# A change to a kernel

A Trainium2 kernel in raw Bass for eight cores. Each change is traced through the code before it is run; then its result is given, and at the end why.

## The inputs

From the reference program:

~~~python
kernel_name = 'mk_prb_d1_jaxref_2048_e792ce'
def setup_inputs(seed: int = 0):
    np.random.seed(seed)
    _w = jnp.asarray
    def _L0_attn_setup():
        import jax, jax.numpy as jnp
        import numpy as np
        BSZ, T, D, N, R = (2, 2048, 2048, 16, 128)
        key = jax.random.key(seed)
        ks = jax.random.split(key, 5)
        x = jax.random.normal(ks[0], (BSZ, T, D), dtype=jnp.float32)
        W_xproj = jax.random.normal(ks[1], (R + 2 * N, D), dtype=jnp.float32) * 0.02
        W_dt = jax.random.normal(ks[2], (D, R), dtype=jnp.float32) * 0.02
        b_dt = jnp.exp(jax.random.uniform(ks[3], (D,), minval=np.log(0.001), maxval=np.log(0.1)).astype(jnp.float32))
        A_log = jax.random.normal(ks[4], (D, N), dtype=jnp.float32) * 0.01
        D_param = jnp.ones((D,), dtype=jnp.float32)
        return {'x': x, 'W_xproj': W_xproj, 'W_dt': W_dt, 'b_dt': b_dt, 'A_log': A_log, 'D_param': D_param}
    _L0_attn_in = _L0_attn_setup()
    def _L0_ffn_setup():
        import jax, jax.numpy as jnp
        import numpy as np
        @jax.custom_vjp
        def ste_sign(x):
            return jnp.sign(x)
        def _ste_fwd(x):
            return (jnp.sign(x), None)
        def _ste_bwd(_, g):
            return (g,)
        ste_sign.defvjp(_ste_fwd, _ste_bwd)
        D_MODEL = 2048
        D_HIDDEN = 8192
        key = jax.random.key(seed)
        k_x, k_up, k_dn = jax.random.split(key, 3)
        x = jax.random.normal(k_x, (2, 2048, D_MODEL), dtype=jnp.float32)
        up_weight = jax.random.normal(k_up, (D_HIDDEN, D_MODEL), dtype=jnp.float32) * 0.02
        down_weight = jax.random.normal(k_dn, (D_MODEL, D_HIDDEN), dtype=jnp.float32) * 0.02
        up_scale = jnp.ones((D_HIDDEN,), dtype=jnp.float32)
        down_scale = jnp.ones((D_MODEL,), dtype=jnp.float32)
        output_scale = jnp.ones((1,), dtype=jnp.float32)
        return {'x': x, 'up_weight': up_weight, 'down_weight': down_weight, 'up_scale': up_scale, 'down_scale': down_scale, 'output_scale': output_scale}
    _L0_ffn_in = _L0_ffn_setup()
    _d = {
        "L0_attn_x": _L0_attn_in["x"],
        "L0_attn_W_xproj": _L0_attn_in["W_xproj"],
        "L0_attn_W_dt": _L0_attn_in["W_dt"],
        "L0_attn_b_dt": _L0_attn_in["b_dt"],
        "L0_attn_A_log": _L0_attn_in["A_log"],
        "L0_attn_D_param": _L0_attn_in["D_param"],
        "L0_ffn_up_weight": _L0_ffn_in["up_weight"],
        "L0_ffn_down_weight": _L0_ffn_in["down_weight"],
        "L0_ffn_up_scale": _L0_ffn_in["up_scale"],
        "L0_ffn_down_scale": _L0_ffn_in["down_scale"],
        "L0_ffn_output_scale": _L0_ffn_in["output_scale"],
    }
    _x0 = _d["L0_attn_x"]
    _d["L0_attn_x"] = jax.random.normal(jax.random.fold_in(jax.random.key(seed), 1), (16, 2048, 2048), dtype=_x0.dtype)
    del _x0
    return _d
~~~

## The kernel

This version passes the check below. Parts that the changes do not touch are left out, as marked.

~~~python
import numpy as np
import ml_dtypes
from contextlib import ExitStack
import concourse.bass as bass
import concourse.mybir as mybir
from concourse.bass_utils import run_bass_kernel_spmd
F32 = mybir.dt.float32
BF16 = mybir.dt.bfloat16
FP8 = mybir.dt.float8e4
AF = mybir.ActivationFunctionType
ALU = mybir.AluOpType
AX = mybir.AxisListType
B_CORE = 2
T = 2048
D = 2048
N = 16
HID = 8192
TT = 512
NT = (B_CORE * T) // TT
SEQ = T // TT
NDC = D // 128
NJ = HID // 128
UPT = NJ + 64
STEPS = NT * NDC
NPOS = STEPS * N
NP = NPOS // 2
PPS = N // 2
NU = NT * UPT
LB = 3
NFB = 3
NWR = 4
NLD = 3
GAP0 = 2.45
SA = NDC + 4
GAP = (NPOS + 12 - UPT * GAP0) / (NU - UPT)
H_LO = -60
H_HI = 2 * NPOS + 160
def unit_pos(m):
    return GAP0 * min(m, UPT) + GAP * max(m - UPT, 0)
def half(pos):
    return max(H_LO, int(np.floor(2 * pos + 1e-6)))
def by_half(positions):
    out = {}
    for i, pos in enumerate(positions):
        out.setdefault(half(pos), []).append(i)
    return out
def is_up(m):
    return m % UPT < NJ
def is_last_down(m):
    return m % UPT >= NJ and (m % UPT - NJ) % 4 == 3
def f_step(m):
    return (m // UPT) * NDC + (m % UPT - NJ) // 4
def bank_uses():
    out, n = [], -1
    for m in range(NU):
        if is_up(m) or (m % UPT - NJ) % 4 == 0:
            n += 1
        out.append(n)
    return out
def f_positions():
    out, pos = [], -100
    for m in range(NU):
        if is_last_down(m):
            pos = max(unit_pos(m) + 6, pos + 3)
            out.append(pos)
    return out
def ln_spots(k):
    return [256 * (k - 1) + 96 + 16 * a + b for a in range(8) for b in (7, 11)]
def plan_loads():
    jobs = []
    for k in range(1, NT):
        for i in range(8):
            jobs.append((256 * (k - 1) + 30 + 6 * i, "stat", k, i))
        for j in range(8):
            jobs.append((ln_spots(k)[2 * j] - 2, "norm", k, j))
    for m in range(UPT):
        for hf in range(2):
            jobs.append((unit_pos(m) - 1, "sign", m, hf))
    jobs.sort(key=lambda j: j[0])
    free = [-1000] * NLD + [-1000] * 3 + [-190] * 4 + [unit_pos(NJ) + 1] * 4
    until = ([1e9] * NLD + [unit_pos(4 * q - 2) for q in (5, 6, 7)]
             + [unit_pos(4 * q - 2) for q in (12, 13, 14, 15)] + [unit_pos(UPT) - 8] * 4)
    turns = [0] * len(free)
    rows = []
    for pos, kind, a, b in jobs:
        e = min((e for e in range(len(free)) if pos < until[e]), key=lambda e: free[e])
        rows.append((kind, a, b, e, turns[e], free[e] + 1, pos))
        turns[e] += 1
        free[e] = pos
    return rows, turns
def carries(k):
    return k % SEQ != SEQ - 1
def carried_steps(s):
    k = s // NDC
    return NDC * (k - k // SEQ - 1) + s % NDC + 1
def in_bank(P):
    return P < SA * PPS and P % PPS in (2, 3, 4)
def st_no(P):
    k = P // 128
    n = 128 * (k - k // SEQ) + P % 128 + 1
    return n - sum(in_bank(i) for i in range(min(P + 1, SA * PPS)))
def first_no(s, n):
    q = carried_steps(s)
    before = (q - 1) + (q - 1 + NDC - 1) // NDC
    return before + 1 + (n >= N // 2 and s % NDC == 0)
def build_nc():
    nc = bass.Bass("TRN2", target_bir_lowering=False, dynamic_dma_scratch_size=4096)
    def dram(name, shape, dt, kind):
        return nc.dram_tensor(name, shape, dt, kind=kind).ap()
# ... lines 110 to 114 left out
    dpar_d = dram("dpar", [128, NDC], F32, "ExternalInput")
    usc_d = dram("usc", [128, NJ], F32, "ExternalInput")
    dsc_d = dram("dsc", [128, NDC], F32, "ExternalInput")
    osc_d = dram("osc", [128, 1], F32, "ExternalInput")
    w_d = dram("w", [UPT, 128, 2048], F32, "ExternalInput")
    idb_d = dram("identb", [128, 128], BF16, "ExternalInput")
    cv_d = dram("cvals", [128, 5], F32, "ExternalInput")
    xt_d = dram("xt", [D, B_CORE * T], F32, "ExternalInput")
    out_d = dram("out", [D, B_CORE * T], F32, "ExternalOutput")
    scr_w = dram("scr_w", [UPT, 128, 2048], FP8, "Internal")
    scr_x = dram("scr_x", [NT, 4, 128, NDC * 128], BF16, "Internal")
    scr_y = dram("scr_y", [D, B_CORE * T], F32, "Internal")
    scr_bc = dram("scr_bc", [NT, 32 * TT], BF16, "Internal")
    stk = ExitStack()
    def sb(name, shape, dt):
        return stk.enter_context(nc.sbuf_tensor(name, shape, dt))
    def pst(name, shape, dt):
        return stk.enter_context(nc.psum_tensor(name, shape, dt))
    def sem(name):
        return stk.enter_context(nc.semaphore(name))
    with stk:
        xn = sb("xn", [128, NDC * TT], BF16)
        xs = sb("xs", [128, NDC * 128], BF16)
        bct = sb("bct", [128, 32 * TT], BF16)
        hid = sb("hid", [128, NJ * TT], BF16)
        w_t = sb("w_t", [128, 2 * 2048], F32)
        acc = sb("acc", [128, 2 * 2048], F32)
# ... lines 142 to 144 left out
        xc = sb("xc", [128, 2 * TT], BF16)
        ld = sb("ld", [128, NLD * 1024], F32)
        xnt = sb("xnt", [128, 2 * 512], BF16)
        xq = sb("xq", [128, 3 * TT], F32)
# ... lines 149 to 159 left out
        dpar_sb = sb("dpar_sb", [128, NDC], F32)
        usc_sb = sb("usc_sb", [128, NJ], F32)
        dsos = sb("dsos", [128, NDC], F32)
        osc_sb = sb("osc_sb", [128, 1], F32)
        cv_sb = sb("cv_sb", [128, 5], F32)
# ... lines 165 to 171 left out
        hidf = hid[:, :].bitcast(F32)
        xnf = xn[:, :].bitcast(F32)
        wx_f, wdt_f = hidf[:, 0:2560], hidf[:, 2560:4608]
        xn_v = xn[:, :].rearrange("p (s c t) -> p s c t", s=4, c=NDC)
        bc0 = zf[0:32, 0:256].bitcast(BF16)
        rows, turns = plan_loads()
        NPL = len(turns)
        place = ([ld[:, i * 1024:(i + 1) * 1024] for i in range(NLD)]
                 + [hidf[:, q * 1024:(q + 1) * 1024] for q in (5, 6, 7, 12, 13, 14, 15)]
                 + [xnf[:, q * 1024:(q + 1) * 1024] for q in range(4)])
        loads_at = by_half([r[5] for r in rows])
        uses_at = by_half([r[6] for r in rows])
        units_at = by_half([unit_pos(m) for m in range(NU)])
        evac_at = by_half([unit_pos(m) + 2.9 for m in range(NU)])
        turn = bank_uses()
        f_pos = f_positions()
        o_add_at = by_half(f_pos)
        y_load_at = by_half([max(p - 8, 16 * s + 34) for s, p in enumerate(f_pos)])
        o_store_at = by_half([p + 2 for p in f_pos])
        w_store_at = by_half([unit_pos(m) + 0.6 for m in range(UPT)])
        w_load_at = by_half([unit_pos(m + UPT - NWR) + 2.1 for m in range(NU - UPT)])
        xn_load_at = by_half([max(unit_pos((k - 1) * UPT + NJ) + 1, 256 * (k - 1) + 224)
                              if k > 1 else unit_pos(UPT) - 7 for k in range(1, NT)])
        s_x0 = [sem(f"s_x0{i}") for i in range(4)]
        s_cst = sem("s_cst")
        s_ld = [sem(f"s_ld{i}") for i in range(NPL)]
        s_wl = [sem(f"s_wl{i}") for i in range(NWR)]
        s_ws = [sem(f"s_ws{i}") for i in range(NWR)]
        s_xss, s_bs, s_xn = sem("s_xss"), sem("s_bs"), sem("s_xn")
        s_xc = [sem("s_xc0"), sem("s_xc1")]
        s_bct = [sem(f"s_bct{i}") for i in range(6)]
        s_xt = [sem("s_xt0"), sem("s_xt1"), sem("s_xt2")]
        s_ys = [sem("s_ys0"), sem("s_ys1"), sem("s_ys2")]
        s_os = [sem("s_os0"), sem("s_os1")]
        s_zf = [sem("s_zf0"), sem("s_zf1")]
        s_dpair = [sem("s_dpair0"), sem("s_dpair1")]
        s_dadd = [None, sem("s_dadd1"), sem("s_dadd2")]
        s_xT, s_prj, s_dmm, s_mm = sem("s_xT"), sem("s_prj"), sem("s_dmm"), sem("s_mm")
        s_junk, s_xnt, s_dr0 = sem("s_junk"), sem("s_xnt"), sem("s_dr0")
# ... lines 211 to 217 left out
        s_scan, s_w, s_prod = sem("s_scan"), sem("s_w"), sem("s_prod")
# ... lines 219 to 221 left out
        s_wcast, s_lnsum, s_lnvar, s_lnnmr = (sem("s_wcast"), sem("s_lnsum"), sem("s_lnvar"),
                                              sem("s_lnnmr"))
        s_u, s_Bu, s_padd, s_fold = sem("s_u"), sem("s_Bu"), sem("s_padd"), sem("s_fold")
        s_y1, s_y = sem("s_y1"), sem("s_y")
        def x0(ts):
            return hidf[:, 8192 + ts * 2048:8192 + (ts + 1) * 2048]
        def wslot(m):
            return wr[:, (m % NWR) * 2048:(m % NWR + 1) * 2048]
        def dslot(s):
            return delta[:, (s % 2) * TT:(s % 2 + 1) * TT]
        def xslot(s):
            return xc[:, (s % 2) * TT:(s % 2 + 1) * TT]
        def uslot(s):
            return u_t[:, (s % 2) * TT:(s % 2 + 1) * TT]
        def tslot(s):
            return xq[:, (s % 3) * TT:(s % 3 + 1) * TT]
        def zslot(s):
            return zf[:, (s % 2) * TT:(s % 2 + 1) * TT]
        def aslot(s):
            return acc[:, (s % 2) * 2048:(s % 2 + 1) * 2048]
        def gslot(s, i):
            return w_t[:, ((3 * s + i) % 2) * 2048:((3 * s + i) % 2 + 1) * 2048]
        def pair_bank(P):
            return ps_h[:, (P % 2) * 1024:(P % 2 + 1) * 1024]
        def by_state(t):
            return t.rearrange("p (n t) -> p n t", n=2)
        def rows_of(t, s):
            k, c = divmod(s, NDC)
            return t[c * 128:(c + 1) * 128, k * TT:(k + 1) * TT]
        def blocks(t):
            return t.rearrange("p (b c) -> p b c", b=4)
        def group_free(G):
            s, i = divmod(G, 3)
            if s < SA:
                return s_padd, 3 * s + 2 * i - 1
            return s_dadd[i], 16 * (s - SA + 1)
        def used(row):
            kind, a, i = row[:3]
            if kind == "stat":
                return s_junk, 8 + 16 * (a - 1) + 2 * i + 2
            if kind == "norm":
                return s_xnt, 16 * a + 2 * i + 2
            return s_sg, 2 * a + i + 1
        def last_used(e):
            return used([r for r in rows if r[3] == e][-1])
        before = {(r[3], r[4] + 1): used(r) for r in rows}
# ... lines 268 to 273 left out
        def tensor_program():
# ... lines 275 to 300 left out
            for h in range(H_LO, H_HI):
# ... lines 302 to 337 left out
                for m in units_at.get(h, ()):
# ... lines 339 to 341 left out
                    else:
                        pe.wait_ge(s_wl[m % NWR], 16 * ((m - UPT) // NWR + 1))
                    q = (j - NJ) % 4
                    if j < NJ or q == 0:
# ... lines 346 to 353 left out
                    if j == 0 and k:
                        pe.wait_ge(s_xn, 64 * k)
                    if NJ <= j < NJ + 4:
                        pe.wait_ge(s_relu, NJ * k + 16 * q + 16)
                    b = turn[m] % NFB
                    for i in range(16):
# ... lines 360 to 366 left out
        def scalar_program():
# ... lines 368 to 377 left out
            def mean_square(k):
                act.wait_ge(s_lnsum, k + 1)
                act.mul(ln[:, 24:28], ln[:, 20:24], -1.0 / D).then_inc(s_lnm, 1)
                act.mul(ln[:, 28:32], ln[:, 16:20], 1.0 / D).then_inc(s_lnm, 1)
                act.wait_ge(s_lnm, 2 * k + 2)
                act.activation(ln[:, 32:36], ln[:, 24:28], AF.Square).then_inc(s_lnm2, 1)
            def rstd(k):
                act.wait_ge(s_lnvar, k + 1)
                act.activation(ln[:, 40:44], ln[:, 36:40], AF.Ln,
                               bias=cv_sb[:, 0:1]).then_inc(s_lnl, 1)
                act.wait_ge(s_lnl, k + 1)
                act.activation(ln[:, 44:48], ln[:, 40:44], AF.Exp,
                               scale=cv_sb[:, 1:2]).then_inc(s_lnrstd, 1)
# ... lines 391 to 404 left out
            for i in range(16):
# ... lines 406 to 410 left out
                               scale=ln[:, 44 + ts:45 + ts],
                               bias=ln[:, 48 + ts:49 + ts]).then_inc(s_xnt, 1)
                if i == 1:
                    act.activation(negA[:, :], negA[:, :], AF.Exp).then_inc(s_negA, 1)
                    act.wait_ge(s_negA, 1)
                    act.mul(negA[:, :], negA[:, :], cv_sb[:, 2:3]).then_inc(s_negA, 1)
                    act.mul(dsos[:, :], dsos[:, :], osc_sb[:, 0:1]).then_inc(s_ds, 1)
                    act.wait_ge(s_negA, 2)
                    act.wait_ge(s_ds, 1)
            act.wait_ge(s_prj, 2)
            act.copy(dr[:, 0:TT], ps_f[:, 0:512]).then_inc(s_dr0, 1)
            for h in range(H_LO, H_HI):
                s, o = divmod(h + 33, 32)
                if o == 0 and 0 <= s < STEPS:
                    c = s % NDC
                    act.wait_ge(s_dmm, s + 1)
                    if s >= 2:
                        act.wait_ge(s_u, s - 1)
                        act.wait_ge(s_dA, 3 * PPS * (s - 1))
                    act.activation(dslot(s), ps_m[:, :], AF.Exp,
                                   bias=bdt_sb[:, c:c + 1]).then_inc(s_sp, 1)
                    act.wait_ge(s_sp, s + 1)
                    act.activation(dslot(s), dslot(s), AF.Ln, bias=1.0).then_inc(s_delta, 1)
                    if s // NDC % SEQ:
                        act.wait_ge(s_delta, s + 1)
# ... lines 436 to 438 left out
                k, o = h // 512 + 1, h % 512 - 192
                if 1 <= k < NT and o == -32:
                    mean_square(k)
                if 1 <= k < NT and o == -24:
                    rstd(k)
                if 1 <= k < NT and 0 <= o < 256 and o % 32 in (18, 26):
                    i = o // 32 * 2 + (o % 32 == 26)
                    ts, g = divmod(i, 4)
                    act.wait_ge(s_xT, 16 * k + i + 1)
                    if g == 0 and (k > 1 or ts):
                        act.wait_ge(s_xss, 16 * (4 * k + ts))
                        act.wait_ge(s_prj, 2 + 4 * (k - 1) + ts)
                    act.copy(xs[:, g * 512:(g + 1) * 512], ps_tr[:, 0:512]).then_inc(s_xs, 1)
                if 1 <= k < NT and 0 <= o < 256 and o % 64 == 61:
                    ts = o // 64
                    act.wait_ge(s_prj, 2 + 4 * (k - 1) + ts + 1)
                    if ts == 0 and k > 1:
                        act.wait_ge(s_dmm, NDC * (k - 1))
                    if k > 1 or ts:
                        act.wait_ge(s_bs, 16 * (1 + 4 * (k - 1) + ts))
                    at = (k % 2) * TT + ts * 128
                    act.copy(dr[:, at:at + 128], ps_m[:, 0:128]).then_inc(s_drbc, 1)
                    act.copy(bc[:, :], ps_m[0:32, 128:256]).then_inc(s_drbc, 1)
                for r in uses_at.get(h, ()):
# ... lines 463 to 474 left out
                    elif kind == "norm":
# ... lines 476 to 479 left out
                        for e in range(2):
                            if i:
                                act.wait_ge(s_xT, 16 * a + 2 * i + e - 1)
                            act.activation(xnt[:, e * 512:(e + 1) * 512],
                                           buf[:, e * 512:(e + 1) * 512], AF.Identity,
                                           scale=ln[:, 44 + ts:45 + ts],
                                           bias=ln[:, 48 + ts:49 + ts]).then_inc(s_xnt, 1)
                    else:
                        if i == 0 and a >= NWR:
                            act.wait_ge(s_mm, a - NWR + 1)
# ... lines 490 to 492 left out
                for back, half in ((14, 0), (-2, 1)):
                    s, o = divmod(h + back, 32)
                    if o == 0 and 0 <= s < STEPS and s // NDC % SEQ:
                        k, c = divmod(s, NDC)
                        if half and c:
                            continue
                        lo, hi = (half * N // 2, (half + 1) * N // 2) if c == 0 else (0, N)
                        act.wait_ge(s_u, s + 1)
                        if c == 0:
# ... lines 502 to 516 left out
                if o == 0 and 0 <= P < NP:
                    s, j = divmod(P, PPS)
                    if j == 0:
                        act.wait_ge(s_delta, s + 1)
                    for e in range(2):
                        col = 2 * P % (NDC * N) + e
                        act.activation(pair_bank(P)[:, e * TT + 1:(e + 1) * TT],
                                       dslot(s)[:, 1:TT], AF.Exp,
                                       scale=negA[:, col:col + 1]).then_inc(s_dA, 1)
                    act.copy(by_state(pair_bank(P))[:, :, 0], cv_sb[:, 3:5]).then_inc(s_dA, 1)
                    if s // NDC % SEQ:
                        k, c = divmod(s, NDC)
                        if j in (0, 4):
                            act.wait_ge(s_first, first_no(s, 2 * j))
                        f = (s % 2) * N + 2 * j
                        act.copy(by_state(Bu[:, P % LB * 1024:(P % LB + 1) * 1024])[:, :, 0],
                                 dA0[:, f:f + 2]).then_inc(s_put, 1)
                s, o = divmod(h - 1, 32)
                if o == 0 and 0 <= s < STEPS:
                    c = s % NDC
                    act.wait_ge(s_sp, min(s + 2, STEPS))
                    act.wait_ge(s_xc[s % 2], 16 * (s // 2 + 1))
                    act.activation(ps_m[:, :], xslot(s), AF.Identity,
                                   scale=dpar_sb[:, c:c + 1]).then_inc(s_dx, 1)
                for m in evac_at.get(h, ()):
                    j = m % UPT
                    b = turn[m] % NFB
                    if is_up(m):
                        act.wait_ge(s_mm, m + 1)
                        if m == 0:
# ... lines 547 to 549 left out
                        if m in (20, 24, 28):
                            act.wait_ge(*last_used(m // 4 - 2))
                        if m in (48, 52, 56, 60):
                            act.wait_ge(*last_used(m // 4 - 6))
                        act.activation(hid[:, j * TT:(j + 1) * TT],
                                       ps_f[:, b * 512:(b + 1) * 512], AF.Relu,
                                       scale=usc_sb[:, j:j + 1]).then_inc(s_relu, 1)
        def vector_program():
# ... lines 558 to 565 left out
            for i in range(16):
                ts, g = divmod(i, 4)
                dve.wait_ge(s_xT, i + 1)
                dve.tensor_copy(xn[:, ts * 2048 + g * 512:ts * 2048 + (g + 1) * 512],
                                ps_trs[i % 2][:, 0:512]).then_inc(s_ev0, 1)
            dve.wait_ge(s_prj, 1)
            dve.tensor_copy(bc0, ps_f[0:32, 512:1024]).then_inc(s_bc0, 1)
            for h in range(H_LO, H_HI):
                P, o = divmod(h, 4)
                if o == 0 and 0 <= P < NP:
                    s, j = divmod(P, PPS)
                    k, c = divmod(s, NDC)
                    b = P % LB
                    dve.wait_ge(s_dA, 3 * P + 3)
                    dve.wait_ge(s_Bu, P + 1)
                    if k % SEQ:
                        dve.wait_ge(s_put, PPS * (carried_steps(s) - 1) + j + 1)
                    bank = pair_bank(P)
                    dve.tensor_tensor_scan(bank, bank, Bu[:, b * 1024:(b + 1) * 1024], 0.0,
                                           ALU.mult, ALU.add).then_inc(s_scan, 1)
                    half = aslot(s)[:, j % 2 * 1024:(j % 2 + 1) * 1024]
                    if j < 2:
                        to = half
                        if j == 0 and s >= 2:
                            dve.wait_ge(s_y, s - 1)
                    elif in_bank(P):
                        to = bank
                    else:
                        i = j // 2 - 1
                        to = gslot(s, i)[:, j % 2 * 1024:(j % 2 + 1) * 1024]
                        if s < SA:
                            if j == 5 and s:
                                dve.wait_ge(*group_free(3 * s - 1))
                        elif (3 * s + i - 2) % 3 == 0 and 3 * s + i - 2 >= 3 * SA:
                            dve.wait_ge(s_dpair[j % 2], 16 * (s - SA + 1))
                        elif j % 2 == 0:
                            dve.wait_ge(*group_free(3 * s + i - 2))
                    if c == 0 and j in (0, 1, 4):
                        if k == 0:
                            dve.wait_ge(s_bct[{0: 1, 1: 3, 4: 5}[j]], 16)
                        elif j != 1:
                            dve.wait_ge(s_bct[{0: 1, 4: 3}[j]], 16 * (k + 1))
                    dve.wait_ge(s_scan, P + 1)
                    of_c = bct[:, (16 + 2 * j) * TT:(18 + 2 * j) * TT]
                    if in_bank(P):
                        col = 2 * P % (NDC * N)
                        n = 3 * s + j - 1
                        dve.tensor_copy(st[:, col:col + 2],
                                        by_state(bank)[:, :, TT - 1]).then_inc(s_st0, 1)
                        dve.wait_ge(s_st0, n)
                        dve.tensor_tensor(to, bank, of_c, ALU.mult).then_inc(s_prod, 1)
                        dve.wait_ge(s_prod, n)
                        dve.wait_ge(s_w, P - 1)
                        dve.tensor_tensor(half, bank, half, ALU.add).then_inc(s_w, 1)
                    else:
                        dve.tensor_tensor(to, bank, of_c, ALU.mult).then_inc(s_w, 1)
                for s in o_add_at.get(h, ()):
                    c = s % NDC
                    m = s // NDC * UPT + NJ + 4 * c + 3
                    b = turn[m] % NFB
                    dve.wait_ge(s_mm, m + 1)
                    dve.wait_ge(s_zf[s % 2], 16 * (s // 2 + 1))
                    if s == 0:
                        dve.wait_ge(s_ds, 1)
                    dve.scalar_tensor_tensor(zslot(s), ps_f[:, b * 512:(b + 1) * 512],
                                             dsos[:, c:c + 1], zslot(s),
                                             ALU.mult, ALU.add).then_inc(s_oadd, 1)
                s, o = divmod(h - 6, 32)
                if o == 0 and 0 <= s < STEPS:
                    dve.wait_ge(s_dx, s + 1)
                    dve.wait_ge(s_xt[s % 3], 16 * (s // 3 + 1))
                    dve.tensor_tensor(tslot(s), ps_m[:, :], tslot(s), ALU.add).then_inc(s_t, 1)
        def gpsimd_program():
            pool = nc.gpsimd
            def sums(k):
                pool.wait_ge(s_junk, 8 + 16 * k)
                if k == 0:
                    pool.wait_ge(s_sum0, 8)
                a = ln[:, 0:16].rearrange("p (c h) -> p c h", h=2)
                pool.tensor_tensor(ln[:, 16:24], a[:, :, 0], a[:, :, 1],
                                   ALU.add).then_inc(s_lnsum, 1)
            def variance(k):
                pool.wait_ge(s_lnm2, k + 1)
                pool.tensor_tensor(ln[:, 36:40], ln[:, 28:32], ln[:, 32:36],
                                   ALU.subtract).then_inc(s_lnvar, 1)
            def shift(k):
                pool.wait_ge(s_lnrstd, k + 1)
                pool.tensor_tensor(ln[:, 48:52], ln[:, 24:28], ln[:, 44:48],
                                   ALU.mult).then_inc(s_lnnmr, 1)
# ... lines 655 to 660 left out
            for h in range(H_LO, H_HI):
                k, o = h // 512 + 1, h % 512
                if 1 <= k < NT and o == 156:
                    sums(k)
                if 1 <= k < NT and o == 164:
                    variance(k)
                if 1 <= k < NT and o == 172:
                    shift(k)
                s, o = divmod(h + 17, 32)
                if o == 0 and 0 <= s < STEPS:
                    pool.wait_ge(s_delta, s + 1)
                    pool.wait_ge(s_xc[s % 2], 16 * (s // 2 + 1))
                    if s >= 2:
                        pool.wait_ge(s_Bu, PPS * (s - 1))
                        if (s - 2) // NDC % SEQ:
                            pool.wait_ge(s_q0, first_no(s - 2, N - 1))
                    pool.tensor_tensor(uslot(s), dslot(s), xslot(s), ALU.mult).then_inc(s_u, 1)
                    if s // NDC % SEQ:
# ... lines 679 to 681 left out
                        pool.wait_ge(s_dA0, q)
                        pool.wait_ge(s_st, st_no(PPS * (s - NDC) + 7))
                        if s < NDC + SA:
                            pool.wait_ge(s_st0, 3 * (s - NDC) + 3)
                        pool.tensor_tensor(d0, d0, st[:, c * N:(c + 1) * N],
                                           ALU.mult).then_inc(s_cp, 1)
                for back, half in ((11, 0), (-5, 1)):
                    s, o = divmod(h + back, 32)
                    if o == 0 and 0 <= s < STEPS and s // NDC % SEQ:
                        k, c = divmod(s, NDC)
                        if half and c:
                            continue
                        lo, hi = (half * N // 2, (half + 1) * N // 2) if c == 0 else (0, N)
                        b = (s % 2) * N
                        pool.wait_ge(s_cp, carried_steps(s))
# ... lines 697 to 700 left out
                if o == 0 and 0 <= P < NP:
                    s, j = divmod(P, PPS)
                    k, c = divmod(s, NDC)
                    if j == 0:
                        pool.wait_ge(s_u, s + 1)
                    if c == 0 and j in (0, 1, 4):
                        if k == 0:
                            pool.wait_ge(s_bct[{0: 0, 1: 2, 4: 4}[j]], 16)
                        elif j != 1:
                            pool.wait_ge(s_bct[{0: 0, 4: 2}[j]], 16 * (k + 1))
                    if P >= LB:
                        pool.wait_ge(s_scan, P - LB + 1)
                    b = P % LB
                    t0 = 1 if k % SEQ else 0
                    pool.tensor_tensor(
                        by_state(Bu[:, b * 1024:(b + 1) * 1024])[:, :, t0:TT],
                        uslot(s)[:, t0:TT].unsqueeze(1).to_broadcast([128, 2, TT - t0]),
                        by_state(bct[:, 2 * j * TT:(2 * j + 2) * TT])[:, :, t0:TT],
                        ALU.mult).then_inc(s_Bu, 1)
                P, o = divmod(h - 1, 4)
                s, j = divmod(P, PPS)
                if o == 0 and 0 <= s < SA and j >= 5:
                    half = aslot(s)[:, j % 2 * 1024:(j % 2 + 1) * 1024]
                    pool.wait_ge(s_w, P + 1)
                    if j == 7:
                        pool.wait_ge(s_padd, 3 * s + 1)
                    pool.tensor_tensor(half, half,
                                       gslot(s, j // 2 - 1)[:, j % 2 * 1024:(j % 2 + 1) * 1024],
                                       ALU.add).then_inc(s_padd, 1)
                for at, e in ((9, 0), (13, 1)):
                    s, o = divmod(h - at, 32)
                    if o == 0 and SA <= s < STEPS:
                        pool.wait_ge(s_w, 8 * s + 3 + e)
                        pool.dma_start(aslot(s)[:, e * 1024:(e + 1) * 1024],
                                       gslot(s, 0)[:, e * 1024:(e + 1) * 1024],
                                       accum_op=ALU.add).then_inc(s_dpair[e], 16)
                s, o = divmod(h - 25, 32)
                if o == 0 and SA <= s < STEPS:
                    pool.wait_ge(s_w, 8 * s + 6)
                    for e in range(2):
                        pool.wait_ge(s_dpair[e], 16 * (s - SA + 1))
                    pool.dma_start(aslot(s), gslot(s, 1), accum_op=ALU.add).then_inc(s_dadd[1], 16)
                s, o = divmod(h - 37, 32)
                if o == 0 and SA <= s < STEPS:
                    pool.wait_ge(s_w, 8 * s + 8)
                    pool.wait_ge(s_dadd[1], 16 * (s - SA + 1))
                    pool.dma_start(aslot(s), gslot(s, 2), accum_op=ALU.add).then_inc(s_dadd[2], 16)
                s, o = divmod(h - 49, 32)
                if o == 0 and 0 <= s < STEPS:
                    a = aslot(s)
                    if s < SA:
                        pool.wait_ge(s_padd, 3 * s + 3)
                    else:
                        pool.wait_ge(s_dadd[2], 16 * (s - SA + 1))
                    pool.tensor_tensor(a[:, 0:1024], a[:, 0:1024], a[:, 1024:2048],
                                       ALU.add).then_inc(s_fold, 1)
                s, o = divmod(h - 53, 32)
                if o == 0 and 0 <= s < STEPS:
                    pool.wait_ge(s_fold, s + 1)
                    pool.wait_ge(s_t, s + 1)
                    pool.tensor_tensor(tslot(s), tslot(s), aslot(s)[:, 0:TT],
                                       ALU.add).then_inc(s_y1, 1)
                s, o = divmod(h - 57, 32)
                if o == 0 and 0 <= s < STEPS:
                    pool.wait_ge(s_y1, s + 1)
                    pool.tensor_tensor(tslot(s), tslot(s), aslot(s)[:, TT:2 * TT],
                                       ALU.add).then_inc(s_y, 1)
        def sync_program():
            sp = nc.sync
            for ts in range(4):
                sp.dma_start(x0(ts), x_d[ts * 128:(ts + 1) * 128, :]).then_inc(s_x0[ts], 16)
            def load_row(r):
                kind, a, i, e, t = rows[r][:5]
                if t:
                    sp.wait_ge(*before[e, t])
                elif e >= NLD + 7:
                    sp.wait_ge(s_mm, NJ)
                elif e >= NLD + 3:
                    sp.wait_ge(s_xnt, 16)
                    sp.wait_ge(s_sum0, 8)
                if kind == "sign":
                    of = w_d[a, :, i * 1024:(i + 1) * 1024]
                else:
                    row = a * TT + (i // 2) * 128
                    of = x_d[row:row + 128, (i % 2) * 1024:(i % 2 + 1) * 1024]
# ... lines 786 to 789 left out
            for ts in range(4):
                sp.wait_ge(s_ev0, 4 * ts + 4)
                sp.dma_start(scr_x[0, ts], xn[:, ts * 2048:(ts + 1) * 2048]).then_inc(s_xss, 16)
            sp.wait_ge(s_bc0, 1)
            sp.dma_start(scr_bc[0].rearrange("(r t) -> r t", r=32), bc0).then_inc(s_bs, 16)
            def load_bct(k, lo, hi, i):
                sp.dma_start(bct[:, lo * TT:hi * TT],
                             scr_bc[k, lo * TT:hi * TT].partition_broadcast(128)
                             ).then_inc(s_bct[i], 16)
            for h in range(H_LO, H_HI):
# ... lines 800 to 802 left out
                s, o = divmod(h + 34, 32)
                if o == 0 and 0 <= s < STEPS:
                    k, c = divmod(s, NDC)
                    if c == 0:
                        sp.wait_ge(s_xss, 64 * (k + 1))
                    if s >= 2:
                        sp.wait_ge(s_dx, s - 1)
                        sp.wait_ge(s_u, s - 1)
                    sp.dma_start(blocks(xslot(s)),
                                 scr_x[k, :, :, c * 128:(c + 1) * 128].rearrange(
                                     "b p t -> p b t")).then_inc(s_xc[s % 2], 16)
                if h == -48:
# ... lines 815 to 819 left out
                o = h - 512 * k
                if 1 <= k < NT and o == -30:
                    sp.wait_ge(s_bs, 16 * (1 + 4 * k))
                    sp.wait_ge(s_Bu, 128 * k - 4)
                    if (k - 1) % SEQ:
                        sp.wait_ge(s_q0, first_no(NDC * k - 1, N - 1))
                    load_bct(k, 0, 8, 0)
                if 1 <= k < NT and o == -17:
                    sp.wait_ge(s_w, 128 * k - 4)
                    load_bct(k, 16, 24, 1)
                if 1 <= k < NT and o == -13:
                    sp.wait_ge(s_Bu, 128 * k)
                    load_bct(k, 8, 16, 2)
                if 1 <= k < NT and o == 0:
                    sp.wait_ge(s_w, 128 * k)
                    load_bct(k, 24, 32, 3)
                for m in w_store_at.get(h, ()):
                    sp.wait_ge(s_sg, 2 * m + 2)
                    sp.dma_start(scr_w[m], wslot(m)).then_inc(s_ws[m % NWR], 16)
                k, o = h // 512 + 1, h % 512 - 192
                if 1 <= k < NT and 0 <= o < 256 and o % 64 == 58:
                    ts = o // 64
                    sp.wait_ge(s_xs, 16 * (k - 1) + 4 * ts + 4)
                    sp.dma_start(scr_x[k, ts], xs[:, :]).then_inc(s_xss, 16)
                if 1 <= k < NT and 0 <= o < 256 and o % 64 == 62:
                    ts = o // 64
                    sp.wait_ge(s_drbc, 8 * (k - 1) + 2 * ts + 2)
                    sp.dma_start(scr_bc[k].rearrange("(r t) -> r t", r=32)[
                        :, ts * 128:(ts + 1) * 128], bc[:, :]).then_inc(s_bs, 16)
                for i in xn_load_at.get(h, ()):
                    k = i + 1
                    sp.wait_ge(s_mm, (k - 1) * UPT + NJ)
                    sp.wait_ge(s_xss, 64 * (k + 1))
                    if k == 1:
                        for e in range(NLD + 7, NLD + 11):
                            if turns[e]:
                                sp.wait_ge(*last_used(e))
                    for ts in range(4):
                        sp.dma_start(xn[:, ts * 2048:(ts + 1) * 2048],
                                     scr_x[k, ts]).then_inc(s_xn, 16)
                for i in w_load_at.get(h, ()):
                    m = i + UPT
                    sp.wait_ge(s_mm, m - NWR + 1)
                    if i < NWR:
                        sp.wait_ge(s_ws[m % NWR], 16 * (UPT // NWR))
                    sp.dma_start(wslot(m), scr_w[m % UPT]).then_inc(s_wl[m % NWR], 16)
                s, o = divmod(h + 8, 32)
                if o == 0 and 0 <= s < STEPS:
                    if s >= 3:
                        sp.wait_ge(s_ys[s % 3], 16 * (s // 3))
                    sp.dma_start(tslot(s), rows_of(xt_d, s)).then_inc(s_xt[s % 3], 16)
                s, o = divmod(h - 60, 32)
                if o == 0 and 0 <= s < STEPS:
                    sp.wait_ge(s_y, s + 1)
                    sp.dma_start(rows_of(scr_y, s), tslot(s)).then_inc(s_ys[s % 3], 16)
                for s in y_load_at.get(h, ()):
                    sp.wait_ge(s_ys[s % 3], 16 * (s // 3 + 1))
                    if s >= 2:
                        sp.wait_ge(s_os[s % 2], 16 * (s // 2))
                    else:
                        sp.wait_ge(s_bs, 16)
                    sp.dma_start(zslot(s), rows_of(scr_y, s)).then_inc(s_zf[s % 2], 16)
                for s in o_store_at.get(h, ()):
                    sp.wait_ge(s_oadd, s + 1)
                    sp.dma_start(rows_of(out_d, s), zslot(s)).then_inc(s_os[s % 2], 16)
            for i in range(3):
                sp.wait_ge(s_ys[i], 16 * ((STEPS - i + 2) // 3))
            for i in range(2):
                sp.wait_ge(s_os[i], 16 * (STEPS // 2))
            for i in range(2):
                sp.wait_ge(s_dpair[i], 16 * (STEPS - SA))
                sp.wait_ge(s_dadd[i + 1], 16 * (STEPS - SA))
        sync_program()
        scalar_program()
        tensor_program()
        vector_program()
        gpsimd_program()
    return nc
def _pack_inputs(W_xproj, W_dt, b_dt, A_log, D_param, up_w, dn_w, us, ds, osf):
    f32 = np.float32
    wx = np.ascontiguousarray(
        np.asarray(W_xproj, f32).T.reshape(16, 128, 160)
        .transpose(1, 0, 2).reshape(128, 16 * 160))
    wdt = np.ascontiguousarray(np.asarray(W_dt, f32).T)
# ... lines 904 to 943 left out
~~~

## The check

Each version is built for the chip and then run in the instruction-level simulator with its race detector on. The run must end, and the outputs must be finite and agree with the reference within bounds. A version can fail by a data race, a semaphore race, a deadlock, NaN or inf, wrong values, a read of memory that it has not written, or a refusal by the build. The simulator fills memory that was never written with NaN and refuses most reads of bytes that still belong to an earlier tile.

## Change 1, to the kernel above

~~~diff
--- before.py
+++ after.py
@@ -93,8 +93,14 @@
 def carried_steps(s):
     k = s // NDC
     return NDC * (k - k // SEQ - 1) + s % NDC + 1
+def early(s):
+    return s < SA or s == STEPS - 1
 def in_bank(P):
-    return P < SA * PPS and P % PPS in (2, 3, 4)
+    return early(P // PPS) and P % PPS in (2, 3, 4)
+def bank_no(s):
+    return 3 * s if s < SA else 3 * SA
+def direct(s):
+    return s >= STEPS - 2
 def st_no(P):
     k = P // 128
     n = 128 * (k - k // SEQ) + P % 128 + 1
@@ -190,8 +196,10 @@
         o_store_at = by_half([p + 2 for p in f_pos])
         w_store_at = by_half([unit_pos(m) + 0.6 for m in range(UPT)])
         w_load_at = by_half([unit_pos(m + UPT - NWR) + 2.1 for m in range(NU - UPT)])
-        xn_load_at = by_half([max(unit_pos((k - 1) * UPT + NJ) + 1, 256 * (k - 1) + 224)
-                              if k > 1 else unit_pos(UPT) - 7 for k in range(1, NT)])
+        xn_load_at = by_half([max(unit_pos((k - 1) * UPT + NJ) + 1 + 6 * ts,
+                                  256 * (k - 1) + 135 + 32 * ts)
+                              if k > 1 else unit_pos(UPT) - 7
+                              for k in range(1, NT) for ts in range(4)])
         s_x0 = [sem(f"s_x0{i}") for i in range(4)]
         s_cst = sem("s_cst")
         s_ld = [sem(f"s_ld{i}") for i in range(NPL)]
@@ -420,7 +428,7 @@
             act.wait_ge(s_prj, 2)
             act.copy(dr[:, 0:TT], ps_f[:, 0:512]).then_inc(s_dr0, 1)
             for h in range(H_LO, H_HI):
-                s, o = divmod(h + 33, 32)
+                s, o = divmod(h + 27, 32)
                 if o == 0 and 0 <= s < STEPS:
                     c = s % NDC
                     act.wait_ge(s_dmm, s + 1)
@@ -531,7 +539,7 @@
                         f = (s % 2) * N + 2 * j
                         act.copy(by_state(Bu[:, P % LB * 1024:(P % LB + 1) * 1024])[:, :, 0],
                                  dA0[:, f:f + 2]).then_inc(s_put, 1)
-                s, o = divmod(h - 1, 32)
+                s, o = divmod(h - 6, 32)
                 if o == 0 and 0 <= s < STEPS:
                     c = s % NDC
                     act.wait_ge(s_sp, min(s + 2, STEPS))
@@ -593,7 +601,10 @@
                     else:
                         i = j // 2 - 1
                         to = gslot(s, i)[:, j % 2 * 1024:(j % 2 + 1) * 1024]
-                        if s < SA:
+                        if s == STEPS - 1:
+                            if j in (5, 6):
+                                dve.wait_ge(*group_free(3 * s - 2 if j == 5 else 3 * s - 1))
+                        elif s < SA:
                             if j == 5 and s:
                                 dve.wait_ge(*group_free(3 * s - 1))
                         elif (3 * s + i - 2) % 3 == 0 and 3 * s + i - 2 >= 3 * SA:
@@ -609,7 +620,7 @@
                     of_c = bct[:, (16 + 2 * j) * TT:(18 + 2 * j) * TT]
                     if in_bank(P):
                         col = 2 * P % (NDC * N)
-                        n = 3 * s + j - 1
+                        n = bank_no(s) + j - 1
                         dve.tensor_copy(st[:, col:col + 2],
                                         by_state(bank)[:, :, TT - 1]).then_inc(s_st0, 1)
                         dve.wait_ge(s_st0, n)
@@ -624,13 +635,18 @@
                     m = s // NDC * UPT + NJ + 4 * c + 3
                     b = turn[m] % NFB
                     dve.wait_ge(s_mm, m + 1)
-                    dve.wait_ge(s_zf[s % 2], 16 * (s // 2 + 1))
+                    if direct(s):
+                        dve.wait_ge(s_y, s + 1)
+                        dve.wait_ge(s_os[s % 2], 16 * (s // 2))
+                    else:
+                        dve.wait_ge(s_zf[s % 2], 16 * (s // 2 + 1))
                     if s == 0:
                         dve.wait_ge(s_ds, 1)
                     dve.scalar_tensor_tensor(zslot(s), ps_f[:, b * 512:(b + 1) * 512],
-                                             dsos[:, c:c + 1], zslot(s),
+                                             dsos[:, c:c + 1],
+                                             tslot(s) if direct(s) else zslot(s),
                                              ALU.mult, ALU.add).then_inc(s_oadd, 1)
-                s, o = divmod(h - 6, 32)
+                s, o = divmod(h - 10, 32)
                 if o == 0 and 0 <= s < STEPS:
                     dve.wait_ge(s_dx, s + 1)
                     dve.wait_ge(s_xt[s % 3], 16 * (s // 3 + 1))
@@ -719,37 +735,37 @@
                         ALU.mult).then_inc(s_Bu, 1)
                 P, o = divmod(h - 1, 4)
                 s, j = divmod(P, PPS)
-                if o == 0 and 0 <= s < SA and j >= 5:
+                if o == 0 and 0 <= s < STEPS and early(s) and j >= 5:
                     half = aslot(s)[:, j % 2 * 1024:(j % 2 + 1) * 1024]
                     pool.wait_ge(s_w, P + 1)
                     if j == 7:
-                        pool.wait_ge(s_padd, 3 * s + 1)
+                        pool.wait_ge(s_padd, bank_no(s) + 1)
                     pool.tensor_tensor(half, half,
                                        gslot(s, j // 2 - 1)[:, j % 2 * 1024:(j % 2 + 1) * 1024],
                                        ALU.add).then_inc(s_padd, 1)
                 for at, e in ((9, 0), (13, 1)):
                     s, o = divmod(h - at, 32)
-                    if o == 0 and SA <= s < STEPS:
+                    if o == 0 and SA <= s < STEPS - 1:
                         pool.wait_ge(s_w, 8 * s + 3 + e)
                         pool.dma_start(aslot(s)[:, e * 1024:(e + 1) * 1024],
                                        gslot(s, 0)[:, e * 1024:(e + 1) * 1024],
                                        accum_op=ALU.add).then_inc(s_dpair[e], 16)
                 s, o = divmod(h - 25, 32)
-                if o == 0 and SA <= s < STEPS:
+                if o == 0 and SA <= s < STEPS - 1:
                     pool.wait_ge(s_w, 8 * s + 6)
                     for e in range(2):
                         pool.wait_ge(s_dpair[e], 16 * (s - SA + 1))
                     pool.dma_start(aslot(s), gslot(s, 1), accum_op=ALU.add).then_inc(s_dadd[1], 16)
                 s, o = divmod(h - 37, 32)
-                if o == 0 and SA <= s < STEPS:
+                if o == 0 and SA <= s < STEPS - 1:
                     pool.wait_ge(s_w, 8 * s + 8)
                     pool.wait_ge(s_dadd[1], 16 * (s - SA + 1))
                     pool.dma_start(aslot(s), gslot(s, 2), accum_op=ALU.add).then_inc(s_dadd[2], 16)
                 s, o = divmod(h - 49, 32)
                 if o == 0 and 0 <= s < STEPS:
                     a = aslot(s)
-                    if s < SA:
-                        pool.wait_ge(s_padd, 3 * s + 3)
+                    if early(s):
+                        pool.wait_ge(s_padd, bank_no(s) + 3)
                     else:
                         pool.wait_ge(s_dadd[2], 16 * (s - SA + 1))
                     pool.tensor_tensor(a[:, 0:1024], a[:, 0:1024], a[:, 1024:2048],
@@ -847,16 +863,13 @@
                     sp.dma_start(scr_bc[k].rearrange("(r t) -> r t", r=32)[
                         :, ts * 128:(ts + 1) * 128], bc[:, :]).then_inc(s_bs, 16)
                 for i in xn_load_at.get(h, ()):
-                    k = i + 1
+                    k, ts = i // 4 + 1, i % 4
                     sp.wait_ge(s_mm, (k - 1) * UPT + NJ)
-                    sp.wait_ge(s_xss, 64 * (k + 1))
-                    if k == 1:
-                        for e in range(NLD + 7, NLD + 11):
-                            if turns[e]:
-                                sp.wait_ge(*last_used(e))
-                    for ts in range(4):
-                        sp.dma_start(xn[:, ts * 2048:(ts + 1) * 2048],
-                                     scr_x[k, ts]).then_inc(s_xn, 16)
+                    sp.wait_ge(s_xss, 64 * k + 16 * (ts + 1))
+                    if k == 1 and turns[NLD + 7 + ts]:
+                        sp.wait_ge(*last_used(NLD + 7 + ts))
+                    sp.dma_start(xn[:, ts * 2048:(ts + 1) * 2048],
+                                 scr_x[k, ts]).then_inc(s_xn, 16)
                 for i in w_load_at.get(h, ()):
                     m = i + UPT
                     sp.wait_ge(s_mm, m - NWR + 1)
@@ -869,10 +882,12 @@
                         sp.wait_ge(s_ys[s % 3], 16 * (s // 3))
                     sp.dma_start(tslot(s), rows_of(xt_d, s)).then_inc(s_xt[s % 3], 16)
                 s, o = divmod(h - 60, 32)
-                if o == 0 and 0 <= s < STEPS:
+                if o == 0 and 0 <= s < STEPS and not direct(s):
                     sp.wait_ge(s_y, s + 1)
                     sp.dma_start(rows_of(scr_y, s), tslot(s)).then_inc(s_ys[s % 3], 16)
                 for s in y_load_at.get(h, ()):
+                    if direct(s):
+                        continue
                     sp.wait_ge(s_ys[s % 3], 16 * (s // 3 + 1))
                     if s >= 2:
                         sp.wait_ge(s_os[s % 2], 16 * (s // 2))
@@ -883,12 +898,12 @@
                     sp.wait_ge(s_oadd, s + 1)
                     sp.dma_start(rows_of(out_d, s), zslot(s)).then_inc(s_os[s % 2], 16)
             for i in range(3):
-                sp.wait_ge(s_ys[i], 16 * ((STEPS - i + 2) // 3))
+                sp.wait_ge(s_ys[i], 16 * ((STEPS - 2 - i + 2) // 3))
             for i in range(2):
                 sp.wait_ge(s_os[i], 16 * (STEPS // 2))
             for i in range(2):
-                sp.wait_ge(s_dpair[i], 16 * (STEPS - SA))
-                sp.wait_ge(s_dadd[i + 1], 16 * (STEPS - SA))
+                sp.wait_ge(s_dpair[i], 16 * (STEPS - 1 - SA))
+                sp.wait_ge(s_dadd[i + 1], 16 * (STEPS - 1 - SA))
         sync_program()
         scalar_program()
         tensor_program()
~~~

### Trace

1. The hunks, in order.
 - Helpers: `early`, `in_bank` (now step 127 too), `bank_no`, `direct` (steps 126 and 127).
 - `xn_load_at`: one entry per quarter of xn.
 - ScalarE softplus: h+33 becomes h+27. ScalarE D*x into ps_m: h-1 becomes h-6.
 - VectorE: new waits before w_t writes in step 127; `n` from `bank_no`; output add from tslot when direct; s_t add from h-6 to h-10.
 - GpSimd: adds into acc with s_padd at step 127; accumulate DMAs end at step 126; fold wait follows `early`.
 - SP: per-quarter xn loads (s_xss, s_xn); y stores and loads skipped when direct; final counts.

2. Constants: NDC=16, STEPS=128, PPS=8, SA=20, SEQ=4, UPT=128, NJ=64, GAP about 1.949. `bank_no(127)=60`, matching 20 steps of 3. `st_no` still sums only below P=160. Its argument is at most 8*111+7, so step 127 never enters it.

3. Could the split xn loads read scr_x early, or block SP? Quarter ts of tile k waits `s_xss >= 64*k + 16*(ts+1)`. The k>=1 stores are serial through xs: ScalarE waits for the previous store before refilling it. The tile 0 stores are finished by SP's own wait for 64 at h=-34. Store (k,ts) is issued at h=512(k-1)+250+64ts and its load no earlier than 512(k-1)+270+64ts. For k=2 the positions are about 439, 445, 455 and 487, before the next tile's first unit at 563. For k=1 the quarter's own place is index NLD+7+ts, the same 2048 bf16 columns. PE still waits `s_xn >= 64*k`. The old contents are covered by `s_mm >= (k-1)*UPT+NJ`. Closed.

4. Does moving softplus break ps_m? exp(s+1) is now at 32s+5 and dx(s) at 32s+6, which waits `s_sp >= min(s+2, STEPS)`. ScalarE issues that exp first, so the wait can be met and PE's old bank contents are consumed before dx overwrites them. s_t(s) follows at 32s+10 through s_dx. The projection copies at h congruent to 29 mod 32 stay after it. PE's own waits on ps_m are in lines left out. GpSimd's u(s) at 32s-17 still trails ln(s) at 32s-27 by s_delta. Nothing printed fails.

5. In-bank work at step 127, P=1018 to 1020: n = 61, 62, 63. s_st0 and s_prod stand at 60, so each wait names its own increment. `s_w >= P-1` covers the earlier writer of the same acc half (j-2). The st copy writes the columns of c=15. GpSimd read them in the s_cp product, and s_cp to s_first to s_put to VectorE orders that read before. Operands are legal: each product or sum has one PSUM input, bank, and one SBUF input. Closed.

6. The GpSimd adds at step 127: j=5, 6, 7 wait `s_w >= P+1`, and j=7 waits `s_padd >= 61`, the j=5 add on the same half. Fold waits 63. The DMA totals are steps 20 to 126, 107 each, equal to `STEPS - 1 - SA`. Closed.

7. The w_t slots at step 127. `gslot(s, i)` picks `(3*s + i) % 2`. Group numbers:
 - j=5 has i=1: 382, slot 0, second half.
 - j=6, 7 have i=2: 383, slot 1.
 Group 381 is not written, as j=2 and 3 are in bank. The last users at step 126 are group 379 (i=1, slot 1, read by the s_dadd[1] DMA) and group 380 (i=2, slot 0, read by the s_dadd[2] DMA). Thus j=5 must follow group 380 and j=6 group 379.

8. The new wait is `group_free(3 * s - 2 if j == 5 else 3 * s - 1)`. For j=5 this is group_free(379) = s_dadd[1] >= 16*107. For j=6 it is group_free(380) = s_dadd[2] >= 16*107. The two are exchanged relative to the slots. The older lines agree on parity: `s < SA` uses `3 * s - 1` at j=5, and the general branch with i=1 also gives 3s-1. So VectorE writes the second half of slot 0 at P=1021 while `pool.dma_start(aslot(s), gslot(s, 2), ...)` of s=126 may still read it. That DMA is issued only after s_dadd[1] reaches 16*107, the very value VectorE waits for.

9. Does another edge close it? VectorE at P=1021 also waits s_dA, s_Bu >= 1022 and s_put. GpSimd waits for the DMA at the fold of step 126: `s_dadd[2] >= 16*107` at h=32*126+49=4081. If Bu(1021) came after it, s_Bu would order the write. The line fixing Bu's lead is left out, yet its neighbours point to about 12 halves: the half-0 `s_first` add sits at 32s-11 and the half-1 one at 32s+5, just behind Bu j=0 and j=4 with their s_bct waits, while SP's bct reload at -13 expects Bu(128k-1), whose scan is at -4. `P >= LB` waits on scan P-3, which also fits. Bu(1021) is then near 4072, before 4081, so s_Bu carries only that the DMA was issued. The Trainium skill's DMA page says completion is known only from the full semaphore increment.

10. Remaining edges: s_dA comes from ScalarE, whose printed waits there do not name s_dadd[2]. s_put rests on s_first, from GpSimd near h=4053. At j=0 `s_y >= 126` concerns step 125. The output add of step 126, which waits s_y >= 127, is at unit_pos(1019)+6, about 2056, h near 4112, after P=1021 at 4084. The s_t add at 4074 waits s_dx and s_xt only. No printed line orders the read before the write. For j=6, 7 group 380's wait implies the s_dadd[1] DMA, so those writes are safe.

11. Direct outputs: s=126 waits `s_y >= 127` and `s_os[0] >= 1008`, 63 stores, the last of s=124. tslot is not reloaded afterwards. s_ys totals are 42 each for s below 126, and `(STEPS - 2 - i + 2) // 3` gives 42, 42, 42. Closed.

12. Forecast: one fault, at step 127, j=5: a VectorE write into w_t slot 0 unordered with the accumulate DMA of step 126 reading it. The race detector should report it whatever the timing. The residual doubt is the unprinted Bu lead, which could order it only if that lead were two halves or fewer.

Verdict before the run: it fails with a data race (chance of passing: 6 in 100).

### Result

The version failed with a data race.

~~~text
RaceCondition: Single-core race (core 0)
WRITE(w_t) without proper synchronization with prior op READ(w_t) that updates s_dadd2 to 1712, but this WRITE only waited on s_dadd2 >= 1696. The prior op is SDMA packets on SWDGE queue 0 (qPoolDynamic) engines 0,1,2,3,4,5,6,7,8,9,10,11,12,13,14,15 (#427 on engine 0).
Prior Instruction I-49170 :  PL DMACopy out=[dt.float32@acc_set:[[4096, 128], [1, 2048]]] in=[dt.float32@w_t_set:[[4096, 128], [1, 2048]]] queue=qPoolDynamic mode=Copy oob_is_err=True cce_op=AluOpType.add single_packet=False ant_dge_precooked=False  update:S[s_dadd2]+=16
Current Instruction I-43493 : DVE TensorTensor out=[dt.float32@w_t_set+1024:[[4096, 128], [1, 1024]]] in=[dt.float32@ps_h_set+1024:[[2048, 128], [1, 1024]], dt.bfloat16@bct_set+13312:[[16384, 128], [1, 1024]]] op=AluOpType.mult  update:S[s_w]++1
~~~

## Trying a fix

Step 8 of the trace found it: in step 127, P=1021 (j=5) waits s_dadd[1] >= 1712, while the slot 0 columns it writes are read by the s_dadd[2] DMA of step 126. Hence the message's s_dadd2 1712 against a waited 1696. The two group numbers must be exchanged.

~~~diff
--- before.py
+++ after.py
@@ -604,5 +604,5 @@
                         if s == STEPS - 1:
                             if j in (5, 6):
-                                dve.wait_ge(*group_free(3 * s - 2 if j == 5 else 3 * s - 1))
+                                dve.wait_ge(*group_free(3 * s - 1 if j == 5 else 3 * s - 2))
                         elif s < SA:
                             if j == 5 and s:
~~~

P=1021 now waits for group 380, s_dadd[2] >= 1712, and P=1022 for group 379 on slot 1. No count changes. The DMA awaited needs only s_w >= 1016 and the earlier s_dadd[1] count, both met before P=1021, so no cycle appears. The remaining risk is a second fault hidden by the first, most likely in the moved ps_m work, whose TensorE waits are left out, or in the direct outputs. Chance of passing: 88 in 100.

The patched version passed the check.

The run confirms the order and the counts: no race, no deadlock, values within bounds; it was not run on a chip. The patch cures the fault, giving up the overlap of P=1021's write with the accumulate DMA of step 126. One word of the forecast is wrong: "needs only s_w >= 1016" leaves out GpSimd's program order, which also puts earlier waits, such as Bu's on `s_scan`, before that DMA.

## Why change 1 failed

Before the change, step 127's j=4 took the branch `elif j % 2 == 0` and waited on `3*s + i - 2` = 380, which covered both halves of slot 0 that the step wrote, j=4's and j=5's. The j=4 product is now in bank and skips the wait, and the wait that the change put at j=5 in its place named group 379.

The deciding rule comes from the Trainium skill's DMA page: only the full semaphore count means completion. A chip could therefore add overwritten w_t data into acc (not run).

The trace in hindsight. The forecast was right. Step 8 decided it, after step 7 had placed groups 380 and 382 on the same slot. Step 9 inferred Bu's lead ("about 12 halves") from neighbouring lines, as the line that fixes it is left out, and step 5's chain and step 10's s_first edge also rested on unprinted lines. The result settles the doubt in steps 9 and 12: s_Bu did not order the write after the DMA. The patched version passed with the two groups exchanged, so the check found no second fault behind the first.

To carry over. When a change skips some of the writes that carried a rotating buffer's release waits, recompute from the slot formula which earlier group last used each slot still written, and check that each moved wait names that group's own semaphore and count, or one that is reached only after them.
